# A change to a kernel

A Trainium2 kernel in raw Bass. Each change is traced through the code before it is run; then its result is given, and at the end why.

## The inputs

From the reference program:

~~~python
kernel_name = 'mk_adaln_ffn_d1_seqx_r4_e3c43f'
~~~

The reference program's inputs, by name, type and shape:

~~~text
x: float32 [16, 256, 512]
cond_2048: float32 [16, 512]
L0_cond_W_emb: float32 [512, 1024]
L0_cond_b_emb: float32 [1024]
L0_cond_g_norm: float32 [512]
L0_cond_W_qkv: float32 [512, 1536]
L0_cond_g_q: float32 [32]
L0_cond_g_k: float32 [32]
L0_cond_W_out: float32 [512, 512]
L0_ffn_w_fc: float32 [2048, 512]
L0_ffn_w_proj: float32 [512, 2048]
~~~

## The kernel

This version passes the check below. Parts that the changes do not touch are left out, as marked.

~~~python
from contextlib import ExitStack
import concourse.bass as bass
from concourse import mybir
F32 = mybir.dt.float32
F16 = mybir.dt.float16
BF16 = mybir.dt.bfloat16
ACT = mybir.ActivationFunctionType
ALU = mybir.AluOpType
AX = mybir.AxisListType.X
P = 128
B, N, D = 16, 256, 512
HEADS = 16
DH = D // HEADS
F = 4 * D
TT = N // P
KT = D // P
FT = F // P
HPG = P // DH
GROUPS = HEADS // HPG
QKV_W = 3 * D
EPS = 1e-6
LOGIT_SCALE = DH ** -0.5
UNITS = FT // 2
VW = DH + 1
MROW = 3 * DH
STACK_ROWS = MROW + 1
ROW_COPIES = 4
LO_Q, HI_Q, HI_K, LO_K = range(4)
# ... lines 29 to 32 left out
WQ_SCALE = 64.0
# ... lines 34 to 38 left out
BEHIND = 2
QKV = [[("qkv", n, k) for k in range(KT)] for n in range(4)]
V = [[("v", t, k) for k in range(KT)] for t in range(TT)]
PROJ0, PROJ1 = [[("proj", t, e) for e in range(UNITS)] for t in range(TT)]
FILLER = [QKV[1][0:2], QKV[1][2:4], PROJ1[0:2], PROJ1[2:4],
          PROJ1[4:5], QKV[2][0:2], QKV[2][2:4], PROJ1[5:6],
          QKV[3][0:2], QKV[3][2:4], PROJ1[6:7], PROJ1[7:8],
          V[0][0:3], PROJ0[0:2], V[0][3:4], []]
# ... lines 47 to 53 stand in the diff
FOLD_AT, RMS_AT, RS2_AT, STAT_AT, OUT1_AT = 11, 3, 12, 14, 14
HSQ_AT = {1: (0,), 2: (1,), 3: (2,), 4: (3,), 5: (4,), 6: (5,), 8: (6,), 9: (7,)}
# ... lines 56 to 69 stand in the diff
def nth(b, per, k):
    return b * per + k
def tile_no(t):
    return TT - t
def live(b):
    return b is not None and not (isinstance(b, int) and b < 0)
def stages(i):
    if not isinstance(i, int):
        return i - 2, i - 1, i, i + 1, i + 2
    return tuple(b if 0 <= b < B else None for b in range(i - 2, i + 3))
def first(b):
    return isinstance(b, int) and b == 0
# ... lines 82 to 88 left out
    _, ffn, att, qkv, pre = stages(i)
# ... lines 90 to 99 left out
def adaln_ffn_kernel(nc, x, xT, condT, w_emb, b_emb, g_norm, g_qk, w_qkv, w_out, w_fcT, w_projT, out):
    with ExitStack() as ctx:
        def sb(name, shape, dt=F32):
            return ctx.enter_context(nc.sbuf_tensor(name, shape, dt))
        def bank(name):
            return ctx.enter_context(nc.psum_tensor(name, [P, 512], F32))
        def sem(name):
            return ctx.enter_context(nc.semaphore(name))
        wq_hi = sb("wq_hi", [P, KT, QKV_W], F16)
        wq_lo = sb("wq_lo", [P, KT, QKV_W], F16)
# ... lines 110 to 113 left out
        ident = sb("ident", [P, P])
# ... lines 115 to 117 left out
        cond_sb = sb("cond_sb", [P, KT, B])
        bemb_sb = sb("bemb_sb", [P, 2 * KT])
# ... lines 120 to 122 left out
        mod_a = sb("mod_a", [P, KT, B])
        mod_s = sb("mod_s", [P, KT, B])
        cur_a = sb("cur_a", [P, KT])
# ... lines 126 to 133 stand in the diff
        colsum = sb("colsum", [P, D])
        xT_sb = sb("xT_sb", [P, KT, N])
        xtok = sb("xtok", [P, TT, D])
        xres = sb("xres", [P, TT, D])
        junk = sb("junk", [P, D], BF16)
# ... lines 139 to 164 left out
        xn1 = sb("xn1", [P, TT, D])
        yT_hi = sb("yT_hi", [P, KT, N], F16)
        yT_lo = sb("yT_lo", [P, KT, N], F16)
        hg = sb("hg", [P, UNITS, 512])
        hq = sb("hq", [P, UNITS, 512])
# ... lines 170 to 178 left out
        res = sb("res", [P, D])
        u = xT_sb
        emb_raw = stk[:, :, :, :].rearrange("p h a n -> p (h a n)").bitcast(F32)
# ... lines 182 to 196 stand in the diff
        YT = [T, FB[1]]
        SB = [bank("SA"), bank("SB")]
# ... lines 199 to 208 stand in the diff
        dma_m = sem("dma_m")
        dma_stk = [sem(f"dma_stk{j}") for j in range(HPG)]
        st_out = sem("st_out")
# ... lines 212 to 217 stand in the diff
        s_ones = sem("s_ones")
        wq_h = sem("wq_h")
        wq_l = sem("wq_l")
        wo_i = sem("wo_i")
        wo_h = sem("wo_h")
        s_abs = sem("s_abs")
# ... lines 224 to 231 stand in the diff
        fc_done = sem("fc_done")
        proj_done = sem("proj_done")
# ... lines 234 to 284 left out
        def run(engine, iteration, qkv_weights, first_weights, last_weights):
            iteration(-2)
            qkv_weights()
            iteration(-1)
            first_weights()
            iteration(0)
            last_weights()
            iteration(1)
            iteration(2)
            with engine.Fori(3, B - 2) as i:
                iteration(i)
            iteration(B - 2)
            iteration(B - 1)
            iteration(B)
            iteration(B + 1)
        def piece_bank(b, n):
# ... lines 301 to 346 stand in the diff
                if late is not None:
                    sp.wait_ge(out_r, nth(late, TT, TT))
                    sp.dma_start(out_t[late], xres[:, :, :]).then_inc(st_out, 16)
# ... lines 350 to 357 stand in the diff
                    if att is not None:
                        sp.wait_ge(s_done, nth(att, HEADS, HEADS))
                    else:
                        sp.wait_ge(emb_done, 1)
                    for j in range(HPG):
                        src, dst = slice(DH * j, DH * j + DH), slice(GROUPS * j, GROUPS * j + GROUPS)
                        for w in range(2):
                            sp.dma_start(stk[0:DH, dst, w, :], qkT[src, :, HI_Q + w, :]).then_inc(dma_stk[j], 16)
                        for c, first in ((1, LO_Q), (2, HI_Q)):
# ... lines 367 to 375 stand in the diff
            with sp.Fori(3, B - 2) as i:
                iteration(i)
            for i in range(B - 2, B + 2):
                iteration(i)
            sp.wait_ge(st_out, nth(B - 1, 16, 16))
        @block.gpsimd
        def _(pool):
            pool.memset(ident[:, :], 0.0).then_inc(c_id, 1)
            pool.wait_ge(c_id, 1)
            pool.affine_select(out=ident[:, :], in_=ident[:, :], compare_op=ALU.not_equal, fill=1.0, base=0,
                               pattern=[[-1, P]], channel_multiplier=1).then_inc(c_pool, 1)
# ... lines 387 to 416 stand in the diff
                    for t in range(TT):
# ... lines 418 to 441 left out
                for h in range(HEADS):
# ... lines 443 to 448 left out
                    if qkv is not None and h in square_at(qkv):
                        n = square_at(qkv)[h]
# ... lines 451 to 478 stand in the diff
                pe.wait_ge(s_tern, 8)
                pe.wait_ge(gelu_r, UNITS)
                for k in range(FT):
                    mm = pe.matmul(FB[0][:, :], ones16[:, :], proj_t[:, k, :], start=(k == 0), stop=(k == FT - 1))
                mm.then_inc(s_cs, 1)
            def split_mm(dst, x_hi, x_lo, w_hi, w_lo, first, last):
                pe.matmul(dst, x_hi, w_hi, start=first, stop=False)
                pe.matmul(dst, x_hi, w_lo, start=False, stop=False)
                return pe.matmul(dst, x_lo, w_hi, start=False, stop=last)
            def qkv_mm(dst, t, n, k):
                return split_mm(dst, xn_hi[:, k, t * P:(t + 1) * P], xn_lo[:, k, t * P:(t + 1) * P],
                                wq_hi[:, k, n * D:(n + 1) * D], wq_lo[:, k, n * D:(n + 1) * D],
                                k == 0, k == KT - 1)
            def iteration(i):
                late, ffn, att, qkv, pre = stages(i)
                def open_turn(use):
                    before = turn(i, use)
# ... lines 496 to 501 stand in the diff
                    if k == KT - 1:
                        mm.then_inc(vproj_done, 1)
                def second(b, t, e):
# ... lines 505 to 507 left out
                    for k in range(2 * e, 2 * e + 2):
# ... lines 509 to 511 left out
                        mm = pe.matmul(FB[t][:, :], hs[:, 1, k // 2, col:col + P], proj_t[:, k, :],
                                       start=False, stop=(k == FT - 1))
                    if e == UNITS - 1:
                        mm.then_inc(proj_done, 1)
                def y_turn(t):
# ... lines 517 to 523 left out
                    for k in range(KT):
                        mm = pe.transpose(YT[t][:, k * P:(k + 1) * P], xn1[:, t, k * P:(k + 1) * P], ident[:, :])
# ... lines 526 to 564 left out
                def values(h):
                    g, j = h // HPG, h % HPG
                    pe.wait_ge(plo_r, nth(att, HEADS, h + 1))
                    if h == 0:
                        pe.wait_ge(vlo_r, nth(att, TT, TT))
                    if j == 0 and (g > 0 or live(att - 1)):
                        pe.wait_ge(o_r, nth(att, GROUPS, g) if g else nth(att - 1, GROUPS, GROUPS))
                    for t in range(TT):
                        dst = PV[:, (t * HPG + j) * VW:(t * HPG + j + 1) * VW]
                        for k in range(TT):
                            ph = p_hi[:, h % (BEHIND + 1), k, t * P:(t + 1) * P]
                            pe.matmul(dst, ph, v_hi[:, k, h, :], start=(k == 0), stop=False)
                            pe.matmul(dst[:, 0:DH], ph, v_lo[:, k, h, :], start=False, stop=False)
                            mm = pe.matmul(dst, p_lo[:, h % (BEHIND + 1), k, t * P:(t + 1) * P], v_hi[:, k, h, :],
                                           start=False, stop=(k == TT - 1))
                    mm.then_inc(pv_done, 1)
                def heads_turn(g):
                    pe.wait_ge(o_r, nth(att, GROUPS, g + 1))
                    open_turn(("heads", g))
                    for t in range(TT):
                        mm = pe.transpose(T[:, t * P:(t + 1) * P], o_sb[:, g % 2, t, :], ident[:, :])
                    mm.then_inc(turned, 1)
                def between(item):
                    kind, n, c = item
                    if kind == "qkv" and qkv is not None:
# ... lines 590 to 600 stand in the diff
                                pe.wait_ge(max_r, nth(att, HEADS, HEADS))
                        mm = qkv_mm(piece_bank(qkv, n)[:, :], t, w, c)
                        if c == KT - 1:
                            mm.then_inc(qk_done, 1)
                    if kind == "proj" and ffn is not None:
                        if isinstance(ffn, int) and ffn == 0:
                            if n == 1:
                                pe.wait_ge(s_tern, 8)
                            else:
                                pe.wait_ge(s_cs, 2)
                        second(ffn, n, c)
                    if kind == "v" and qkv is not None:
                        value_proj(n, c)
# ... lines 614 to 647 left out
                for n in range(UNITS):
                    if ffn is not None:
# ... lines 650 to 655 left out
                        for m in range(2):
                            dst = FB[(n + 1) % 2][:, m * N:(m + 1) * N]
                            for k in range(KT):
                                w = fc_t[:, k, (2 * n + m) * P:(2 * n + m + 1) * P]
                                pe.matmul(dst, w, yT_hi[:, k, :], start=(k == 0), stop=False)
                                mm = pe.matmul(dst, w, yT_lo[:, k, :], start=False, stop=(k == KT - 1))
                        mm.then_inc(fc_done, 1)
                    if att is not None and n == 1:
                        group_max(3)
                    if n == MAX_TURN_UNIT and att is not None:
                        pe.wait_ge(max_r, nth(att, HEADS, HEADS))
                        open_turn(("max", 0))
                        for t in range(TT):
                            mm = pe.transpose(T[0:HEADS, t * P:(t + 1) * P], rowmax[:, t, :], ident[:, :])
                        mm.then_inc(turned, 1)
                for item in QKV[0]:
                    between(item)
                for h in range(HEADS):
                    if att is not None:
                        scores(h)
                    if isinstance(i, int) and i == 0 and h == PROJ_SUM_AT:
# ... lines 677 to 682 stand in the diff
                        values(h - BEHIND)
                    kind, n = TURN_AT.get(h, (None, 0))
                    if kind == "piece" and qkv is not None:
                        pe.wait_ge(qkn_r, nth(qkv, 4, n + 1))
                        open_turn(("piece", n))
                        for k in range(KT):
                            mm = pe.transpose(T[:, k * P:(k + 1) * P], qkn[:, n % 2, k * P:(k + 1) * P], ident[:, :])
                        mm.then_inc(turned, 1)
                    if kind == "rms" and pre is not None:
                        pe.wait_ge(rx_r, nth(pre, 1, 1))
                        open_turn(("rms", 0))
                        for t in range(TT):
                            mm = pe.matmul(T[:, t * P:(t + 1) * P], rx[:, t:t + 1].to_broadcast([P, P]),
                                           ident[:, :], start=True, stop=True)
                        mm.then_inc(turned, 1)
                    if kind == "heads" and att is not None:
                        heads_turn(n)
                    if kind == "stats" and ffn is not None:
                        pe.wait_ge(fold_r, nth(ffn, 1, 1))
                        open_turn(("stats", 0))
                        for s in range(2):
                            for t in range(TT):
                                mm = pe.matmul(T[:, s * TT + t:s * TT + t + 1], accf[:, s, t * P:(t + 1) * P],
                                               ones[:, 0:1], start=True, stop=True)
# ... lines 707 to 731 stand in the diff
                    act.wait_ge(cur_s_r, nth(qkv, 1, 1))
# ... lines 733 to 735 left out
                    for k in range(KT):
                        act.activation(xn_hi[:, k, :], u[:, k, :], ACT.Identity, bias=cur_s[:, k:k + 1]
                                       ).then_inc(xhi_r, 1)
                if ffn is not None:
                    for t in range(TT):
                        act.wait_ge(nb1_r, nth(ffn, TT, t + 1))
                        act.activation(xn1[:, t, :], SB[t][:, :], ACT.Identity, bias=nb1[:, t:t + 1],
                                       scale=rs1[:, t:t + 1]).then_inc(xn1_r, 1)
# ... lines 744 to 750 left out
                if pre is not None:
# ... lines 752 to 754 left out
                    for t in range(TT):
                        if t or live(pre - 1):
                            act.wait_ge(ssx_r, nth(pre, TT, t) if t else nth(pre - 1, TT, TT))
                        act.activation(junk[:, :], xtok[:, t, :], ACT.Square, accum_out=ssx[:, t:t + 1]
# ... lines 759 to 767 stand in the diff
                            act.wait_ge(hlo_r, nth(ffn - 1, UNITS, UNITS))
                            act.wait_ge(sumh_r, nth(ffn - 1, UNITS - 1, UNITS - 1))
                        act.activation(hg[:, n, :], FB[(n + 1) % 2][:, :], ACT.Gelu, scale=g_fc16[:, 0:1]
# ... lines 771 to 774 left out
                        act.activation(hs[:, 0, n, :], hg[:, n, :], ACT.Identity, scale=g_inv[:, 0:1]
# ... lines 776 to 778 left out
                for h in range(HEADS):
                    if isinstance(i, int) and i == -1 and WO_AT.get(h) == "hi":
# ... lines 781 to 790 stand in the diff
                        act.activation(src, src, ACT.Exp, scale=LOGIT_SCALE).then_inc(p32_r, 1)
# ... lines 792 to 797 left out
                                       ).then_inc(phi_r, 1)
# ... lines 799 to 804 stand in the diff
                        if n >= 2 or live(qkv - 1):
                            act.wait_ge(ssq_r, nth(qkv, 4, n - 1) if n >= 2 else nth(qkv - 1, 4, 3 + n))
# ... lines 807 to 812 stand in the diff
                        act.wait_ge(turned, turn(i, ("piece", n)) + 1)
# ... lines 814 to 816 left out
                        act.activation(qkT[:, :, (HI_Q, HI_K)[w], t * P:(t + 1) * P], T[:, :].rearrange("p (k n) -> p k n", k=KT),
                                       ACT.Identity, scale=g_k[:, 0:1] if w else 1.0).then_inc(qkhi_r, 1)
# ... lines 819 to 826 left out
            def square_hidden(b, n):
                if live(b - 1) and n == 0:
                    act.wait_ge(sumq_r, nth(b - 1, UNITS - 1, UNITS - 1))
                act.activation(hq[:, n, :], hg[:, n, :], ACT.Square).then_inc(hsq_r, 1)
            def value_hi(b, t):
# ... lines 832 to 834 left out
                act.activation(v_hi[:, t, :, 0:DH], QB[t][:, :].rearrange("p (h d) -> p h d", h=HEADS),
                               ACT.Copy, scale=V_SCALE / QKV_SCALE).then_inc(vhi_r, 1)
# ... lines 837 to 842 left out
            run(act, iteration, qkv_weights, nothing, lambda: act.wait_ge(s_gam, 7))
        @block.vector
        def _(dve):
            dve.wait_ge(ld_const, 64)
# ... lines 847 to 878 stand in the diff
                dve.wait_ge(s_gam, 2 * w + 1)
# ... lines 880 to 889 stand in the diff
                    dve.wait_ge(ld_wo, 16)
                    for k in range(KT):
                        blk = wo_raw[:, k * D + k * P:k * D + (k + 1) * P]
                        dve.tensor_tensor(blk, blk, ident[:, :], ALU.add).then_inc(wo_i, 1)
                if step == "lo":
                    dve.wait_ge(wo_h, 1)
                    dve.scalar_tensor_tensor(wo_lo[:, :, :].rearrange("p k n -> p (k n)"), wo_raw, WO_SCALE,
                                             wo_hi[:, :, :].rearrange("p k n -> p (k n)"), ALU.mult, ALU.subtract
                                             ).then_inc(wo_h, 1)
            def proj_magnitude():
                magnitude(1)
                dve.tensor_scalar(g_fc16[:, :], gam[:, 0:1], 1.0 / XN_SCALE, None, ALU.mult).then_inc(s_gam, 1)
                dve.reciprocal(g_inv[:, :], gam[:, 0:1]).then_inc(s_gam, 1)
# ... lines 903 to 911 stand in the diff
                    dve.wait_ge(cur_s_r, nth(b, 1, 1))
                dve.wait_ge(xhi_r, nth(b, KT, k + 1))
                dve.scalar_tensor_tensor(xn_lo[:, k, :], u[:, k, :], cur_s[:, k:k + 1], xn_hi[:, k, :],
                                         ALU.add, ALU.subtract).then_inc(xlo_r, 1)
            def value_lo(b, t):
                dve.wait_ge(vhi_r, nth(b, TT, t + 1))
                dve.scalar_tensor_tensor(v_lo[:, t, :, :], QB[t][:, :].rearrange("p (h d) -> p h d", h=HEADS),
                                         V_SCALE / QKV_SCALE, v_hi[:, t, :, 0:DH], ALU.mult, ALU.subtract).then_inc(vlo_r, 1)
# ... lines 920 to 927 left out
            def norm_stats(b, t):
                dve.wait_ge(y_done, nth(b, TT, t + 1))
                dve.bn_stats(bn[:, t, :], SB[t][:, :]).then_inc(bn_r, 1)
                dve.wait_ge(c_pool, C_POOL)
# ... lines 932 to 972 left out
            def iteration(i):
# ... lines 974 to 1008 left out
                        input_lo(qkv, k)
# ... lines 1010 to 1017 stand in the diff
                        if live(att - 1):
                            dve.wait_ge(dma_m, nth(att - 1, 16, 16))
                        dve.tensor_scalar(mrow[0:HEADS, :], T[0:HEADS, 0:N], -1.0, None, ALU.mult
                                          ).then_inc(unturned, 1)
                    if ffn is not None:
                        dve.wait_ge(hhi_r, nth(ffn, UNITS, n + 1))
                        dve.scalar_tensor_tensor(hs[:, 1, n, :], hg[:, n, :], g_inv[:, 0:1], hs[:, 0, n, :],
                                                 ALU.mult, ALU.subtract).then_inc(hlo_r, 1)
                    if n == MSX_UNIT and pre is not None:
                        dve.wait_ge(ssx_r, nth(pre, TT, TT))
                        dve.tensor_scalar(msx[:, :], ssx[:, :], 1.0 / D, EPS, ALU.mult, ALU.add).then_inc(msx_r, 1)
                if late is not None:
                    residual(late, 0)
                for h in range(HEADS):
                    if att is not None:
# ... lines 1033 to 1036 left out
                        dve.tensor_tensor(p_lo[:, h % (BEHIND + 1), :, :],
                                          SB[h % 2][:, :].rearrange("p (k n) -> p k n", k=TT),
# ... lines 1039 to 1044 stand in the diff
                        ternary(1, PROJ_AT[h])
                    if isinstance(i, int) and i == 1 and h == COLSUM_AT:
                        dve.wait_ge(s_cs, 1)
                        dve.tensor_copy(colsum[:, :], FB[0][:, :]).then_inc(s_cs, 1)
# ... lines 1049 to 1051 left out
                    if qkv is not None and h in square_at(qkv):
# ... lines 1053 to 1056 left out
                        dve.tensor_reduce(ssq[:, n % 2, :], sq[:, n % 2, :, :], AX, ALU.add).then_inc(ssq_r, 1)
# ... lines 1058 to 1084 left out
                    if kind == "stats" and ffn is not None:
# ... lines 1086 to 1088 left out
                        dve.tensor_scalar(st[:, :, :].rearrange("p s t -> p (s t)"), T[:, 0:2 * TT], 1.0 / F, None,
                                          ALU.mult).then_inc(unturned, 1)
                        dve.wait_ge(unturned, turn(i, ("stats", 0)) + 1)
                        dve.tensor_tensor(st2[:, :], st[:, 0, :], st[:, 0, :], ALU.mult).then_inc(st2_r, 1)
# ... lines 1093 to 1100 left out
                    if h == STAT_AT and ffn is not None:
                        dve.wait_ge(rs2_r, nth(ffn, 1, 1))
                        dve.tensor_scalar(c1[:, :], st[:, 0, :], g_inv[:, 0:1], None, ALU.mult).then_inc(c_r, 1)
                        dve.tensor_scalar(c2[:, :], rs2[:, :], g_both[:, 0:1], None, ALU.mult).then_inc(c_r, 1)
# ... lines 1105 to 1110 left out
                    value_lo(qkv, 0)
                if att is not None:
# ... lines 1113 to 1119 stand in the diff
    import concourse.bacc as bacc
    from concourse.bass_utils import run_bass_kernel_spmd
# ... lines 1122 to 1145 left out
~~~

## The check

Each version is built for the chip and then run in the instruction-level simulator with its race detector on. The run must end, and the outputs must be finite and agree with the reference within bounds. A version can fail by a data race, a semaphore race, a deadlock, NaN or inf, wrong values, a read of memory that it has not written, or a refusal by the build. The simulator fills memory that was never written with NaN and refuses most reads of bytes that still belong to an earlier tile.

## Change 1, to the kernel above

~~~diff
--- before.py
+++ after.py
@@ -47,7 +47,7 @@
 END = V[1][0:1] + [HEADS - 2] + V[1][1:2] + [HEADS - 1] + V[1][2:4]
 SQUARE_AT = {0: 0, 2: 1, 7: 2, 10: 3}
 NORM_AT = {3: 0, 5: 1, 9: 2, 12: 3}
-FIRST_FILLER = {0: QKV[1], 1: QKV[2], 2: QKV[3], 5: V[0][0:2], 6: V[0][2:4]}
+FIRST_FILLER = {0: QKV[1], 1: QKV[2], 2: QKV[3], 5: V[0][0:2], 6: V[0][2:4], 9: V[1][0:2], 10: V[1][2:4]}
 FIRST_SQUARE_AT, FIRST_NORM_AT = {0: 0, 1: 1, 4: 2, 6: 3}, {3: 0, 5: 1, 7: 2, 9: 3}
 TURN_AT = {4: ("piece", 0), 6: ("heads", 0), 7: ("piece", 1), 8: ("rms", 0), 10: ("heads", 1),
            11: ("piece", 2), 12: ("stats", 0), 13: ("piece", 3), 14: ("heads", 2)}
@@ -56,14 +56,14 @@
 SUMS_BEFORE = {0: [("h", n) for n in range(1, 6)], 7: [("h", 6), ("h", 7)] + [("q", n) for n in range(1, 5)],
                10: [("q", n) for n in range(5, 8)]}
 SUMS_AFTER_LOW = 5
-WO_AT = {1: "add", 2: "hi", 8: "lo"}
-FC_ABS_AT = {5: 2, 8: 3, 11: 0, 14: 1}
-PROJ_ABS_AT = {0: 0, 2: 1, 4: 3}
-PROJ_LAST_ABS_AT, PROJ_SUM_AT = 1, 3
-FC_AT = {0: 0, 2: 1, 4: 2, 6: 3}
-VECTOR_LOWS = [(0, 1), (0, 3)]
-POOL_LOWS = [(0, 0), (0, 2), (1, 3), (1, 0), (1, 1), (1, 2)]
-PROJ_AT, PROJ_LOW_AT = {7: 3, 11: 0, 15: 1}, {4: 3, 8: 0, 12: 1}
+MAGIC = 1.5 * 2.0 ** 23
+WO_AT = {9: "add", 10: "hi", 14: "lo"}
+FC_ABS_AT, FC_SUM_AT = {0: 1, 2: 2, 5: 3}, 12
+FC_ROUND_UNIT = {0: 0, 1: 1, 2: 2, 3: 3}
+PROJ_ABS_UNIT, PROJ_ABS_AT, PROJ_SUM_AT = {4: 0, 5: 1}, {1: 2, 3: 3}, 5
+PROJ_ROUND_AT = {7: 0, 9: 1, 11: 2, 13: 3}
+FC_AT, PROJ_AT = {1: 0, 2: 1, 5: 2, 6: 3}, {8: 0, 10: 1, 12: 2, 14: 3}
+WQ_LOW_UNIT = 2
 COLSUM_AT = 1
 def place(h):
     return h % HPG * GROUPS + h // HPG
@@ -126,8 +126,9 @@
         cur_s = sb("cur_s", [P, KT])
         parts = sb("parts", [P, 2, 4])
         gam = sb("gam", [P, 2])
-        thr = sb("thr", [P, 2])
-        nthr = sb("nthr", [P, 2])
+        den = sb("den", [P, 2])
+        inv = sb("inv", [P, 2])
+        magic = sb("magic", [P, 1])
         g_fc16 = sb("g_fc16", [P, 1])
         g_inv = sb("g_inv", [P, 1])
         g_both = sb("g_both", [P, 1])
@@ -182,15 +183,12 @@
         fc_raw = fc_t[:, :, :].rearrange("p k n -> p (k n)").bitcast(F32)
         hs_raw = hs[:, :, :, :].rearrange("p a u n -> p (a u n)").bitcast(F32)
         proj_raw = proj_t[:, :, :].rearrange("p k n -> p (k n)").bitcast(F32)
-        hg_raw = hg[:, 0:4, :].rearrange("p u n -> p (u n)")
-        wq_raw = [buf[:, k * QKV_W:(k + 1) * QKV_W] for buf in (fc_raw, hs_raw) for k in range(2)]
-        wo_raw = hg_raw
-        ffn_raw = [[hs_raw[:, 0:F], hs_raw[:, F:2 * F], proj_raw[:, 0:F], proj_raw[:, F:2 * F]],
-                   [hs_raw[:, 0:F], hs_raw[:, F:2 * F], hg_raw, proj_raw[:, 0:F]]]
-        PROJ_ORDER = (3, 0, 1, 2)
-        low = [buf[:, :, :].rearrange("p k n -> p (k n)").bitcast(F16)[:, 0:F] for buf in (xn1, xres)]
-        def chunk_no(w, k):
-            return 4 * w + (k if w == 0 else PROJ_ORDER.index(k))
+        hg_raw = hg[:, :, :].rearrange("p u n -> p (u n)")
+        hq_raw = hq[:, :, :].rearrange("p u n -> p (u n)")
+        wq_raw = [fc_raw[:, 0:F], fc_raw[:, F:2 * F], hs_raw[:, 0:F]]
+        wo_raw = hg_raw[:, F:2 * F]
+        ffn_raw = [[proj_raw[:, 0:F], proj_raw[:, F:2 * F], hs_raw[:, F:2 * F], hg_raw[:, 0:F]],
+                   [hq_raw[:, 0:F], hq_raw[:, F:2 * F], hs_raw[:, 0:F], hg_raw[:, F:2 * F]]]
         QB = [bank("QA"), bank("QB")]
         T = bank("T")
         FB = [bank("F0"), bank("F1")]
@@ -199,10 +197,11 @@
         PV = bank("PV")
         MB = [[FB[1], PV, QB[0], QB[1]]] * 2 + [[SB[0], PV, QB[0], QB[1]]] * 2
         ld_const = sem("ld_const")
-        ld_emb = sem("ld_emb")
-        ld_wq = [sem(f"ld_wq{k}") for k in range(KT)]
+        ld_emb = [sem(f"ld_emb{k}") for k in range(KT)]
+        ld_wq = [sem(f"ld_wq{w}") for w in range(3)]
         ld_wo = sem("ld_wo")
-        ld_ffn = [sem(f"ld_ffn{k}") for k in range(4)]
+        ld_fc = [sem(f"ld_fc{k}") for k in range(4)]
+        ld_proj = [sem(f"ld_proj{k}") for k in range(4)]
         ld_xT = sem("ld_xT")
         ld_xtok = sem("ld_xtok")
         ld_xres = sem("ld_xres")
@@ -212,6 +211,8 @@
         c_id = sem("c_id")
         c_pool = sem("c_pool")
         emb_done = sem("emb_done")
+        emb_copied = sem("emb_copied")
+        emb_turned = sem("emb_turned")
         s_bemb = sem("s_bemb")
         s_mod = sem("s_mod")
         s_gk = sem("s_gk")
@@ -224,8 +225,8 @@
         s_tot = sem("s_tot")
         s_gam = sem("s_gam")
         s_thr = sem("s_thr")
-        s_lt = sem("s_lt")
-        s_lt_v = sem("s_lt_v")
+        s_round = sem("s_round")
+        s_cut = sem("s_cut")
         s_tern = sem("s_tern")
         s_cs = sem("s_cs")
         y_done = sem("y_done")
@@ -301,46 +302,44 @@
             return SB[n - 2] if first(b) and n >= 2 else QB[n % 2]
         def nothing():
             pass
-        C_POOL = 6
+        C_POOL = 7
         block = ctx.enter_context(nc.Block())
         @block.sync
         def _(sp):
             for dst, src in ((cond_sb[:, :, :], condT.rearrange("(k p) b -> p k b", p=P)),
                              (bemb_sb[:, :], b_emb), (gn_sb[:, :], g_norm), (gqk_sb[:, :], g_qk)):
                 sp.dma_start(dst, src).then_inc(ld_const, 16)
-            sp.dma_start(emb_raw.rearrange("p (k n) -> p k n", k=KT),
-                         w_emb.rearrange("(k p) n -> p k n", p=P)).then_inc(ld_emb, 16)
-            def ffn_weights(ks):
+            for k in range(KT):
+                sp.dma_start(emb_raw[:, k * 2 * D:(k + 1) * 2 * D], w_emb[k * P:(k + 1) * P, :]).then_inc(ld_emb[k], 16)
+            def fc_weights(ks):
                 for k in ks:
-                    if k < 2:
-                        sp.wait_ge(wq_l, KT)
-                    sp.dma_start(ffn_raw[0][k], w_fcT[k * P:(k + 1) * P, :]).then_inc(ld_ffn[k], 16)
-            def proj_weights():
-                for k in (0, 1, 3, 2):
-                    sp.wait_ge(s_tern, (1, 2, 2, 3)[k])
+                    sp.dma_start(ffn_raw[0][k], w_fcT[k * P:(k + 1) * P, :]).then_inc(ld_fc[k], 16)
+            def proj_weights(ks):
+                for k in ks:
                     if k == 2:
+                        sp.wait_ge(wq_l, 3)
+                    if k == 3:
                         sp.wait_ge(wo_h, 2)
                     sp.dma_start(ffn_raw[1][k].rearrange("p (k n) -> p k n", k=KT),
                                  w_projT[k * KT * P:(k + 1) * KT * P, :].rearrange("(k p) n -> p k n", p=P)
-                                 ).then_inc(ld_ffn[k], 16)
+                                 ).then_inc(ld_proj[k], 16)
             def iteration(i):
                 late, ffn, att, qkv, pre = stages(i)
                 if pre is not None:
                     if live(pre - 1):
                         sp.wait_ge(ssx_r, nth(pre - 1, TT, TT))
                     sp.dma_start(xtok[:, :, :], x_t[pre]).then_inc(ld_xtok, 16)
-                if isinstance(i, int) and i == 0:
-                    proj_weights()
                 if isinstance(i, int) and i == -1:
-                    sp.dma_start(wo_raw.rearrange("p (k n) -> p k n", k=KT),
-                                 w_out.rearrange("(k p) n -> p k n", p=P)).then_inc(ld_wo, 16)
-                    ffn_weights((2, 3))
+                    fc_weights((0, 1))
                 if pre is not None:
                     if live(pre - 1):
                         sp.wait_ge(xlo_r, nth(pre - 1, KT, KT))
                     sp.dma_start(xT_sb[:, :, :], xT[pre]).then_inc(ld_xT, 16)
                 if isinstance(i, int) and i == -1:
-                    ffn_weights((0, 1))
+                    fc_weights((2, 3))
+                    sp.dma_start(wo_raw.rearrange("p (k n) -> p k n", k=KT),
+                                 w_out.rearrange("(k p) n -> p k n", p=P)).then_inc(ld_wo, 16)
+                    proj_weights((0, 1, 2))
                 if att is not None:
                     sp.wait_ge(unturned, turn(i, ("max", 0)) + 1)
                     sp.dma_start(stk[MROW:MROW + 1, :, 0, :], mrow[0:HEADS, :]).then_inc(dma_m, 16)
@@ -350,8 +349,6 @@
                 if ffn is not None:
                     if live(ffn - 1):
                         sp.wait_ge(st_out, nth(ffn - 1, 16, 16))
-                    else:
-                        sp.wait_ge(s_tern, 8)
                     sp.dma_start(xres[:, :, :], x_t[ffn]).then_inc(ld_xres, 16)
                 if qkv is not None:
                     sp.wait_ge(unturned, turn(i, ("piece", 3)) + 1)
@@ -367,9 +364,11 @@
                             sp.dma_start(stk[DH * c:DH * c + DH, dst, :, :], qkT[src, :, first:first + 3:2, :]
                                          ).then_inc(dma_stk[j], 16)
             iteration(-2)
-            for k in range(KT):
-                sp.dma_start(wq_raw[k], w_qkv[k * P:(k + 1) * P, :]).then_inc(ld_wq[k], 16)
+            for w in range(3):
+                sp.dma_start(wq_raw[w].rearrange("p (k n) -> p k n", k=KT),
+                             w_qkv[:, w * D:(w + 1) * D].rearrange("(k p) n -> p k n", p=P)).then_inc(ld_wq[w], 16)
             iteration(-1)
+            proj_weights((3,))
             iteration(0)
             iteration(1)
             iteration(2)
@@ -387,30 +386,14 @@
             pool.memset(ones[:, :], 1.0).then_inc(c_pool, 1)
             pool.memset(ones16[:, :], 1.0).then_inc(c_pool, 1)
             pool.memset(half[:, :], -0.5).then_inc(c_pool, 1)
+            pool.memset(magic[:, :], MAGIC).then_inc(c_pool, 1)
             pool.memset(sq[:, :, :, DH:DH + 1], EPS * QKV_SCALE ** 2).then_inc(c_pool, 1)
             pool.memset(v_hi[:, :, :, DH:VW], 1.0).then_inc(c_pool, 1)
             pool.wait_ge(c_pool, C_POOL)
-            def last_weights():
-                for w, k in POOL_LOWS:
-                    if w == 1 and k not in PROJ_LOW_AT.values():
-                        below(1, k)
             def first_weights():
                 pool.wait_ge(emb_done, 1)
                 pool.wait_ge(rqk_r, 4)
                 pool.memset(stk[MROW:STACK_ROWS, :, 1, :], 1.0).then_inc(s_ones, 1)
-                for w, k in POOL_LOWS:
-                    if w == 0:
-                        below(0, k)
-            def below(w, k):
-                done = chunk_no(w, k)
-                pool.wait_ge(ld_ffn[k], 16 * (w + 1))
-                if (w, k) == POOL_LOWS[0]:
-                    pool.wait_ge(s_ones, 1)
-                if (w, k) == POOL_LOWS[0] or done == 4:
-                    pool.wait_ge(s_thr, 2 * (w + 1))
-                if done >= 2:
-                    pool.wait_ge(s_tern, done - 1)
-                pool.tensor_scalar(low[done % 2], ffn_raw[w][k], nthr[:, w:w + 1], None, ALU.is_lt).then_inc(s_lt, 1)
             def iteration(i):
                 late, ffn, att, qkv, pre = stages(i)
                 if ffn is not None:
@@ -451,28 +434,30 @@
                         pool.wait_ge(ssq_r, nth(qkv, 4, n + 1))
                         pool.tensor_tensor(rqk[:, n % 2, :], ssq[:, n % 2, :], half[:, :], ALU.pow
                                            ).then_inc(rqk_r, 1)
-                    if isinstance(i, int) and i == 0 and h in PROJ_LOW_AT:
-                        below(1, PROJ_LOW_AT[h])
                     if h == RMS_AT and pre is not None:
                         pool.wait_ge(msx_r, nth(pre, 1, 1))
                         pool.tensor_tensor(rx[:, :], msx[:, :], half[:, 0:TT], ALU.pow).then_inc(rx_r, 1)
                     if h == RS2_AT and ffn is not None:
                         pool.wait_ge(var2_r, nth(ffn, 1, 1))
                         pool.tensor_tensor(rs2[:, :], var2[:, :], half[:, 0:TT], ALU.pow).then_inc(rs2_r, 1)
-            run(pool, iteration, nothing, first_weights, last_weights)
+            run(pool, iteration, nothing, first_weights, nothing)
         @block.tensor
         def _(pe):
             pe.wait_ge(c_pool, C_POOL)
             pe.wait_ge(ld_const, 64)
-            pe.wait_ge(ld_emb, 16)
             w_emb_sb = emb_raw.rearrange("p (k n) -> p k n", k=KT)
+            for k in range(KT):
+                pe.wait_ge(ld_emb[k], 16)
+                for n in range(2):
+                    mm = pe.matmul(FB[n][0:B, :], cond_sb[:, k, :], w_emb_sb[:, k, n * D:(n + 1) * D],
+                                   start=(k == 0), stop=(k == KT - 1))
+            mm.then_inc(emb_done, 1)
+            pe.wait_ge(emb_copied, 2)
             for m in range(2 * KT):
-                for k in range(KT):
-                    mm = pe.matmul(FB[0][:, m * B:(m + 1) * B], w_emb_sb[:, k, m * P:(m + 1) * P],
-                                   cond_sb[:, k, :], start=(k == 0), stop=(k == KT - 1))
-            mm.then_inc(emb_done, 1)
+                mm = pe.transpose(PV[:, m * B:(m + 1) * B], xn1[0:B, m // KT, m % KT * P:(m % KT + 1) * P],
+                                  ident[0:B, 0:B])
+            mm.then_inc(emb_turned, 1)
             def weight_sums(w):
-                pe.wait_ge(s_mod, 2 * KT)
                 pe.wait_ge(s_abs, 4 * (w + 1))
                 pe.matmul(FB[w][:, 0:4], ones[:, :], parts[:, w, :], start=True, stop=True).then_inc(s_tot, 1)
             def column_sums():
@@ -496,6 +481,8 @@
                     if not (isinstance(before, int) and before == 0):
                         pe.wait_ge(unturned, before)
                 def value_proj(t, k):
+                    if k == 0 and first(qkv):
+                        pe.wait_ge(wq_l, 3)
                     if k == 0:
                         pe.wait_ge(qkn_r, nth(qkv, 4, (1 if first(qkv) else 3) + t))
                     mm = qkv_mm(QB[t][:, :], t, 2, k)
@@ -590,11 +577,9 @@
                         t, w = PIECES[n]
                         if n == 0 and c == 0:
                             pe.wait_ge(xlo_r, nth(qkv, KT, KT))
-                            if isinstance(qkv, int) and qkv == 0:
-                                pe.wait_ge(wq_l, KT)
                         if c == 0:
                             if first(qkv):
-                                pass
+                                pe.wait_ge(wq_l, w + 1)
                             elif n >= 2:
                                 pe.wait_ge(qkn_r, nth(qkv, 4, n - 1))
                             elif att is not None:
@@ -677,6 +662,8 @@
                         weight_sums(1)
                     if isinstance(i, int) and i == 1 and h == COLSUM_AT:
                         column_sums()
+                    if isinstance(i, int) and i == -1 and h == FC_SUM_AT:
+                        weight_sums(0)
                     for item in filler(i, h):
                         between(item)
                     if att is not None and h >= BEHIND:
@@ -707,25 +694,31 @@
                         mm.then_inc(turned, 1)
                 for item in END:
                     if isinstance(item, tuple):
-                        between(item)
+                        if not first(qkv):
+                            between(item)
                     elif att is not None:
                         values(item)
                 if att is not None:
                     heads_turn(GROUPS - 1)
-            run(pe, iteration, nothing, lambda: weight_sums(0), nothing)
+            run(pe, iteration, nothing, nothing, nothing)
         @block.scalar
         def _(act):
             def qkv_weights():
-                for k in range(KT):
-                    act.wait_ge(ld_wq[k], 16)
-                    act.activation(wq_hi[:, k, :], wq_raw[k], ACT.Identity, scale=WQ_SCALE).then_inc(wq_h, 1)
+                for w in range(3):
+                    act.wait_ge(ld_wq[w], 16)
+                    act.activation(wq_hi[:, :, w * D:(w + 1) * D], wq_raw[w].rearrange("p (k n) -> p k n", k=KT),
+                                   ACT.Identity, scale=WQ_SCALE).then_inc(wq_h, 1)
             def magnitudes(w, k):
-                n = 4 * w + ((2, 3, 0, 1), (0, 1, 3, 2))[w][k]
-                act.wait_ge(ld_ffn[k], 16 * (w + 1))
-                if n:
-                    act.wait_ge(s_abs, n)
+                act.wait_ge((ld_fc, ld_proj)[w][k], 16)
+                if w or k:
+                    act.wait_ge(s_abs, 4 * w + k)
                 act.activation(acc[:, :, :].rearrange("p s n -> p (s n)").bitcast(BF16), ffn_raw[w][k], ACT.Abs,
                                accum_out=parts[:, w, k:k + 1]).then_inc(s_abs, 1)
+            def rounded(w, k):
+                act.wait_ge(s_thr, 2 * (w + 1))
+                act.wait_ge(s_abs, 4 * w + 4)
+                act.activation(ffn_raw[w][k], ffn_raw[w][k], ACT.Identity, bias=magic[:, 0:1],
+                               scale=inv[:, w:w + 1]).then_inc(s_round, 1)
             def iteration(i):
                 late, ffn, att, qkv, pre = stages(i)
                 if qkv is not None:
@@ -759,9 +752,13 @@
                                        ).then_inc(ssx_r, 1)
                 if ffn is not None:
                     act.preload_act_table(ACT.Gelu)
+                if isinstance(i, int) and i == -1:
+                    magnitudes(0, 0)
                 for n in range(UNITS):
-                    if isinstance(i, int) and i == 0 and n in PROJ_ABS_AT:
-                        magnitudes(1, PROJ_ABS_AT[n])
+                    if isinstance(i, int) and i == 0 and n in FC_ROUND_UNIT:
+                        rounded(0, FC_ROUND_UNIT[n])
+                    if isinstance(i, int) and i == 0 and n in PROJ_ABS_UNIT:
+                        magnitudes(1, PROJ_ABS_UNIT[n])
                     if ffn is not None:
                         act.wait_ge(fc_done, nth(ffn, UNITS, n + 1))
                         if live(ffn - 1) and n == 0:
@@ -781,10 +778,6 @@
                         act.wait_ge(wo_i, KT)
                         act.activation(wo_hi[:, :, :].rearrange("p k n -> p (k n)"), wo_raw, ACT.Identity,
                                        scale=WO_SCALE).then_inc(wo_h, 1)
-                    if isinstance(i, int) and i == -1 and h in FC_ABS_AT:
-                        magnitudes(0, FC_ABS_AT[h])
-                    if isinstance(i, int) and i == 0 and h == PROJ_LAST_ABS_AT:
-                        magnitudes(1, 2)
                     if att is not None:
                         act.wait_ge(s_done, nth(att, HEADS, h + 1))
                         src = SB[h % 2][:, :]
@@ -799,6 +792,10 @@
                         if ffn is not None:
                             for n in HSQ_AT.get(h, ()):
                                 square_hidden(ffn, n)
+                    if isinstance(i, int) and i == 0 and h in PROJ_ABS_AT:
+                        magnitudes(1, PROJ_ABS_AT[h])
+                    if isinstance(i, int) and i == 0 and h in PROJ_ROUND_AT:
+                        rounded(1, PROJ_ROUND_AT[h])
                     if qkv is not None and h in square_at(qkv):
                         n = square_at(qkv)[h]
                         act.wait_ge(qk_done, nth(qkv, 4, n + 1))
@@ -807,6 +804,8 @@
                         act.activation(sq[:, n % 2, :, 0:DH],
                                        piece_bank(qkv, n)[:, :].rearrange("p (h d) -> p h d", h=HEADS),
                                        ACT.Square, scale=DH ** -0.5).then_inc(qsq_r, 1)
+                    if isinstance(i, int) and i == -1 and h in FC_ABS_AT:
+                        magnitudes(0, FC_ABS_AT[h])
                     kind, n = TURN_AT.get(h, (None, 0))
                     if kind == "piece" and qkv is not None:
                         t, w = PIECES[n]
@@ -847,32 +846,29 @@
             dve.wait_ge(c_pool, C_POOL)
             dve.tensor_tensor(g_k[:, :], gqk_sb[:, 0:1], gqk_sb[:, 1:2], ALU.mult).then_inc(s_gk, 1)
             dve.tensor_scalar(bemb_sb[:, 0:KT], bemb_sb[:, 0:KT], 1.0, None, ALU.add).then_inc(s_bemb, 1)
+            dve.wait_ge(emb_done, 1)
+            for n in range(2):
+                dve.tensor_copy(xn1[0:B, n, :], FB[n][0:B, :]).then_inc(emb_copied, 1)
+            dve.wait_ge(s_bemb, 1)
+            dve.wait_ge(emb_turned, 1)
             for k in range(KT):
-                dve.wait_ge(wq_h, k + 1)
-                dve.scalar_tensor_tensor(wq_lo[:, k, :], wq_raw[k], WQ_SCALE, wq_hi[:, k, :], ALU.mult, ALU.subtract
-                                         ).then_inc(wq_l, 1)
-            dve.wait_ge(s_bemb, 1)
-            dve.wait_ge(emb_done, 1)
-            for k in range(KT):
-                dve.tensor_scalar(mod_a[:, k, :], FB[0][:, k * B:(k + 1) * B], bemb_sb[:, k:k + 1],
+                dve.tensor_scalar(mod_a[:, k, :], PV[:, k * B:(k + 1) * B], bemb_sb[:, k:k + 1],
                                   gn_sb[:, k:k + 1], ALU.add, ALU.mult).then_inc(s_mod, 1)
-                dve.tensor_scalar(mod_s[:, k, :], FB[0][:, (KT + k) * B:(KT + k + 1) * B],
+                dve.tensor_scalar(mod_s[:, k, :], PV[:, (KT + k) * B:(KT + k + 1) * B],
                                   bemb_sb[:, KT + k:KT + k + 1], None, ALU.add).then_inc(s_mod, 1)
             dve.wait_ge(s_mod, 2 * KT)
+            def wq_low(w):
+                dve.wait_ge(wq_h, w + 1)
+                dve.scalar_tensor_tensor(wq_lo[:, :, w * D:(w + 1) * D], wq_raw[w].rearrange("p (k n) -> p k n", k=KT),
+                                         WQ_SCALE, wq_hi[:, :, w * D:(w + 1) * D], ALU.mult, ALU.subtract
+                                         ).then_inc(wq_l, 1)
+            wq_low(0)
             def ternary(w, k):
-                done = chunk_no(w, k)
                 dst = fc_t[:, k, :] if w == 0 else proj_t[:, 4 * k:4 * k + 4, :].rearrange("p k n -> p (k n)")
-                if (w, k) in VECTOR_LOWS:
-                    dve.wait_ge(ld_ffn[k], 16 * (w + 1))
-                    if done >= 2:
-                        dve.wait_ge(s_tern, done - 1)
-                    dve.tensor_scalar(low[done % 2], ffn_raw[w][k], nthr[:, w:w + 1], None, ALU.is_lt
-                                      ).then_inc(s_lt_v, 1)
-                    dve.wait_ge(s_lt_v, VECTOR_LOWS.index((w, k)) + 1)
-                else:
-                    dve.wait_ge(s_lt, POOL_LOWS.index((w, k)) + 1)
-                dve.scalar_tensor_tensor(dst, ffn_raw[w][k], thr[:, w:w + 1], low[done % 2], ALU.is_gt,
-                                         ALU.subtract).then_inc(s_tern, 1)
+                dve.wait_ge(s_round, 4 * w + k + 1)
+                dve.tensor_scalar(dst, ffn_raw[w][k], MAGIC, 1.0, ALU.subtract, ALU.min).then_inc(s_cut, 1)
+                dve.wait_ge(s_cut, 4 * w + k + 1)
+                dve.tensor_scalar(dst, dst, -1.0, None, ALU.max).then_inc(s_tern, 1)
             def magnitude(w):
                 dve.wait_ge(s_tot, w + 1)
                 dve.tensor_reduce(gam[:, w:w + 1], FB[w][:, 0:4], AX, ALU.add).then_inc(s_gam, 1)
@@ -880,10 +876,9 @@
                 dve.tensor_scalar(gam[:, w:w + 1], gam[:, w:w + 1], 1.0 / (D * F), None, ALU.mult
                                   ).then_inc(s_gam, 1)
                 dve.wait_ge(s_gam, 2 * w + 2)
-                dve.tensor_scalar(thr[:, w:w + 1], gam[:, w:w + 1], EPS, 0.5, ALU.add, ALU.mult
-                                  ).then_inc(s_thr, 1)
+                dve.tensor_scalar(den[:, w:w + 1], gam[:, w:w + 1], EPS, None, ALU.add).then_inc(s_thr, 1)
                 dve.wait_ge(s_thr, 2 * w + 1)
-                dve.tensor_scalar(nthr[:, w:w + 1], thr[:, w:w + 1], -1.0, None, ALU.mult).then_inc(s_thr, 1)
+                dve.reciprocal(inv[:, w:w + 1], den[:, w:w + 1]).then_inc(s_thr, 1)
                 dve.wait_ge(s_thr, 2 * w + 2)
             def out_weights(step):
                 if step == "add":
@@ -903,9 +898,6 @@
                 dve.scalar_tensor_tensor(g_both[:, :], gam[:, 0:1], -1.0, gam[:, 1:2], ALU.mult, ALU.mult
                                          ).then_inc(s_gam, 1)
             def last_weights():
-                for k in PROJ_ORDER:
-                    if k not in PROJ_AT.values():
-                        ternary(1, k)
                 dve.wait_ge(s_gam, 7)
             def input_lo(b, k):
                 if k == 0:
@@ -1010,8 +1002,9 @@
                 if late is not None:
                     result(late, 0)
                 for n in range(UNITS):
-                    if isinstance(i, int) and i == 0 and n in FC_AT:
-                        ternary(0, FC_AT[n])
+                    if isinstance(i, int) and i == -1 and n == WQ_LOW_UNIT:
+                        wq_low(1)
+                        wq_low(2)
                     maxes(MAX_BEFORE_LOW[n])
                     if n == MAX_TURN_UNIT and att is not None:
                         dve.wait_ge(turned, turn(i, ("max", 0)) + 1)
@@ -1039,6 +1032,10 @@
                                           p_hi[:, h % (BEHIND + 1), :, :], ALU.subtract).then_inc(plo_r, 1)
                     if isinstance(i, int) and i == -1 and h in WO_AT:
                         out_weights(WO_AT[h])
+                    if isinstance(i, int) and i == -1 and h == FC_SUM_AT:
+                        magnitude(0)
+                    if isinstance(i, int) and i == 0 and h in FC_AT:
+                        ternary(0, FC_AT[h])
                     if isinstance(i, int) and i == 0 and h == PROJ_SUM_AT:
                         proj_magnitude()
                     if isinstance(i, int) and i == 0 and h in PROJ_AT:
@@ -1113,7 +1110,7 @@
                     heads_lo(att, GROUPS - 1)
                 if qkv is not None:
                     value_lo(qkv, 1)
-            run(dve, iteration, nothing, lambda: magnitude(0), last_weights)
+            run(dve, iteration, nothing, nothing, last_weights)
 def kernel(x, cond_2048, L0_cond_W_emb, L0_cond_b_emb, L0_cond_g_norm, L0_cond_W_qkv, L0_cond_g_q, L0_cond_g_k,
            L0_cond_W_out, L0_ffn_w_fc, L0_ffn_w_proj):
     import numpy as np
~~~

### Trace

1. Hunks in order.
- Constants: `FIRST_FILLER` gains V[1] at h=9,10; new `MAGIC`, schedule tables and `WQ_LOW_UNIT`; the LOWS lists go.
- Tiles: `thr`, `nthr` become `den`, `inv`, `magic`.
- Aliases: raw weights now sit in fc_t, proj_t, hs, hg and hq; `low` goes.
- Semaphores: `ld_emb[4]`, `ld_wq[3]`, `ld_fc`, `ld_proj`, `emb_copied`, `emb_turned`, `s_round`, `s_cut`.
- `C_POOL` goes from 6 to 7. SP loads are reordered; the `s_tern` wait before xres goes.
- Pool: `below` goes, with its `s_ones` wait.
- PE: the embedding is computed transposed through FB[0], FB[1], xn1 and PV; `weight_sums` loses its `s_mod` wait; `wq_l` waits go per third; END is skipped for the first qkv.
- ACT: `rounded`, moved `magnitudes`. DVE: `wq_low`, new `ternary`, reciprocal in `magnitude`.

2. Pool constants. Increments of `c_pool`: affine_select, ones, ones16, half, magic, sq, v_hi. That is 7, equal to `C_POOL = 7`. ACT reads `magic` after `s_thr`, which DVE raises after its own `c_pool` wait, so the memset precedes it.

3. Embedding. `emb_raw` holds KT*2D = 4096 floats; chunk k is 1024 of them, each with its own semaphore. PE does `FB[n][0:B, :]`, lhsT [128,16], rhs [128,512]: one bank each, k=0 starts, k=3 stops, and the two open groups sit in different banks. DVE waits `emb_done`, copies into `xn1[0:B, n, :]`, and PE waits `emb_copied` 2. Transposes m=0..7 take [16,128] with `ident[0:B,0:B]` to PV columns 16m..16m+15. m=0..3 come from n=0 (scale), m=4..7 from n=1 (shift), matching `(KT + k) * B` in DVE. FB is read out before PE passes `emb_copied`, so the dropped `s_mod` wait leaves FB[0] safe. Is PV overwritten early? PE's first later PV use belongs to att=0, after `pe.wait_ge(xlo_r, ...)` for qkv 0, which DVE raises after `dve.wait_ge(s_mod, 2 * KT)`. ACT's first xn1 write (i=1) follows `nb1_r` from DVE, which had passed `emb_turned`.

4. QKV weights. `wq_raw[w]` is F = 2048 = KT*D floats. ACT raises `wq_h` to w+1 after `ld_wq[w]`; DVE waits it and raises `wq_l`. `wq_low(0)` stands before DVE's iteration(-2): does that block? SP issues the wq loads after its iteration(-2), whose `live(pre - 1)` waits are off, and PE's embedding comes before on DVE. ACT's iteration(-2) only has the pre work visible. No cycle shows. `wq_low(1)` and `(2)` run at unit 2 of i=-1. PE waits `w + 1` at c==0, and `value_proj` waits 3 at k==0, all after the DVE point that can be reached without those products. The wq_hi writes are covered because DVE waited `wq_h`.

5. V[1] for the first qkv. PE h=9 runs V[1][0:2], h=10 the rest; k=3 raises `vproj_done`. QB[1] held piece 1; `qkn_r` 2 comes from DVE at h=5 by `FIRST_NORM_AT`. END skips tuples only when `first(qkv)`, so V[1] runs once. `value_lo(qkv, 1)` still comes at the end.

6. Raw weight storage. hs, hg, hq, proj_t and fc_t each give 4096 floats, two slots of 2048.
- fc 0,1 go to proj_raw and fc 3 to hg first half, all fresh; fc 2 goes to hs second half, disjoint from `wq_raw[2]` in the first half.
- wo goes to hg second half. proj 0,1 go to hq.
- proj 2 overwrites `wq_raw[2]` after `wq_l` 3, which also implies the ACT reads ended.
- proj 3 overwrites wo_raw after `wo_h` 2: ACT's read gave 1, DVE's low gave 2.
- Ternary fc k writes fc_t, formerly `wq_raw[0]` and `[1]`, both consumed by i=-1.
- Ternary proj k writes proj_t, whose fc 0,1 raw were last read by DVE at i=0 h=1 and 2, before h=8; each read is closed by the `s_cut` wait.

7. Does ACT overwrite hg or hs at i=1 while ternary(1,3) (DVE h=14, i=0) still reads? `s_gam` 7 comes at h=5, so it does not cover this. But ACT's first Gelu waits `fc_done`, and ACT waited `nb1_r` of ffn=0 earlier in i=1; DVE produces that after h=14, past its `s_cut` 8 wait. Ordered; hq squares are later still. The xres load no longer needs `s_tern`, since `low` no longer lives in xres.

8. Magnitudes by hand. i=-1 ACT: (0,0) before the units, (0,1) h=0, (0,2) h=2, (0,3) h=5; `s_abs` 1..4. PE h=12 waits 4, sums in FB[0]; DVE h=12 reads `s_tot` 1, raises `s_thr` 1,2. i=0 ACT: rounded 0..3 in units 0..3 (`s_round` 1..4), magnitudes (1,0), (1,1) in units 4,5, (1,2) h=1, (1,3) h=3; waits 4,5,6,7 match. PE h=5 waits 8, writes FB[1]; the row maxima that use FB[1] ended before the max turn's `max_r` wait. DVE h=5 raises `s_thr` 4 and `s_gam` to 7 in all. ACT h=7 waits `s_thr` 4.

9. Is there a cycle at h=5? PE's weight_sums(1) follows scores(5), which needs low parts of earlier heads only; ACT's h=3 work needs s_done of head 3. DVE h=5 needs s_tot, which PE gives before values(3). ACT h=7 then proceeds. Ternary fc at h=1,2,5,6 finds `s_round` ready; proj at 8,10,12,14 follows ACT rounds at 7,9,11,13. `ld_proj[3]` is issued after SP's iteration(-1), whose piece-3 wait PE, ACT and DVE reach on their own. At i=-1, DVE h=9 waits `ld_wo`, issued after ssx_r and xlo_r only; ACT h=10 follows `wo_i`.

10. Arithmetic. ACT gives w*inv + 1.5*2^23 in fp32, as the Trainium skill's ScalarE page describes one fused multiply-add, so the sum rounds to an integer. DVE subtracts MAGIC, takes min 1, then max -1 after `s_cut`. Integers of this size are exact in a 2-byte float. It equals the threshold at half of gam+EPS except at ties.

11. The removed Pool wait on `s_ones`. Does the reader of the stk ones row still have an order? Formerly `below` carried the memset's completion to DVE through s_lt. The scores code that reads stk is left out, and any wait on `s_ones` there is unseen. The semaphore is still raised, so a direct waiter is plausible, but no printed line shows it. This stays the open place.

12. Other legality: `den` and `inv` are [P,2] and `magic` is [P,1] in SBUF, read as [P,1] columns, with each written before use; growth is 4 bytes of data. PSUM reads on DVE take one PSUM input. No printed line uses a removed name.

13. Forecast: everything printed closes. The riskiest new access is proj 2 loaded over `wq_raw[2]`, closed by `sp.wait_ge(wq_l, 3)`. The residue is a race on the stk ones row if `s_ones` has no other waiter. A pass is expected.

Verdict before the run: it passes the check (chance of passing: 75 in 100).

### Result

The version passed the check. It also gave the right result on a Trainium2 chip.

## Why change 1 passed

A near version failed with a semaphore race:

~~~text
SemaphoreRace: SP (I-74) increments semaphore 109:ld_ffn0 from 16 to 32 and is not ordered after Activation (I-5043)'s wait for it >= 16, which can be met by SP (I-67) (incremented it to 16) and also by this update: on hardware the wait may pass after either.
~~~

From that version to this one:

~~~diff
--- before.py
+++ after.py
@@ -201,5 +201,6 @@
         ld_wq = [sem(f"ld_wq{w}") for w in range(3)]
         ld_wo = sem("ld_wo")
-        ld_ffn = [sem(f"ld_ffn{k}") for k in range(4)]
+        ld_fc = [sem(f"ld_fc{k}") for k in range(4)]
+        ld_proj = [sem(f"ld_proj{k}") for k in range(4)]
         ld_xT = sem("ld_xT")
         ld_xtok = sem("ld_xtok")
@@ -313,5 +314,5 @@
             def fc_weights(ks):
                 for k in ks:
-                    sp.dma_start(ffn_raw[0][k], w_fcT[k * P:(k + 1) * P, :]).then_inc(ld_ffn[k], 16)
+                    sp.dma_start(ffn_raw[0][k], w_fcT[k * P:(k + 1) * P, :]).then_inc(ld_fc[k], 16)
             def proj_weights(ks):
                 for k in ks:
@@ -322,5 +323,5 @@
                     sp.dma_start(ffn_raw[1][k].rearrange("p (k n) -> p k n", k=KT),
                                  w_projT[k * KT * P:(k + 1) * KT * P, :].rearrange("(k p) n -> p k n", p=P)
-                                 ).then_inc(ld_ffn[k], 16)
+                                 ).then_inc(ld_proj[k], 16)
             def iteration(i):
                 late, ffn, att, qkv, pre = stages(i)
@@ -709,5 +710,5 @@
                                    ACT.Identity, scale=WQ_SCALE).then_inc(wq_h, 1)
             def magnitudes(w, k):
-                act.wait_ge(ld_ffn[k], 16 * (w + 1))
+                act.wait_ge((ld_fc, ld_proj)[w][k], 16)
                 if w or k:
                     act.wait_ge(s_abs, 4 * w + k)
~~~

The weak place is the early projection loads. In `proj_weights`, k=0 and k=1 now go to `hq_raw` with no wait of their own, after the fc loads and the `w_out` load, and k=2 waits only `wq_l` 3; none of these follows ACT's reads in `magnitudes(0, k)`. What keeps it right is one semaphore per load: `ld_fc[k]` and `ld_proj[k]` each take a single 16, and `act.wait_ge((ld_fc, ld_proj)[w][k], 16)` can be met by that load alone.

The near version put both loads on `ld_ffn[k]`. Its message names `ld_ffn0`: SP I-74 takes it from 16 to 32, unordered after Activation I-5043's wait for 16, which I-67 was meant to satisfy. By the code these are the `w_projT` load, the wait in `magnitudes(0, 0)` and the `w_fcT` load.

The message states the rule. The Trainium skill's DMA page gives the chip reason: with two DMAs in flight on one semaphore, early engine completions of the second can fill the count before the first has landed.

The kernel before the change also shared `ld_ffn[k]`. There `sp.wait_ge(s_tern, (1, 2, 2, 3)[k])` held each projection load until at least the first fc chunk had been made ternary. That comes after ACT's waits in all four `magnitudes(0, k)`, through `s_abs` 4 and `s_thr`.

The trace in hindsight. The forecast was right. One sentence of step 10 is too exact: it says the result equals the threshold except at ties. `inv` is a rounded reciprocal, so a weight very close to the threshold can also fall on the other side. At an exact tie, rounding to even gives 0, as the old strict compares did. The counts recompute: `c_pool` 7, `s_abs` waits 4 to 7 for the projection, `s_gam` 7.

The deciding property was never tested, though. Step 6 placed projection chunks 0 and 1 in hq and step 8 counted `s_abs`, but no step asked whether two unordered loads share a counter; step 1 merely listed the new names.

Steps 9 and 11 rested partly on left-out lines: the body of `scores`, and the reader of the ones row in `stk`. The pass settles the doubt of step 11 for the checker: no race was reported on that row. The chip gave the right result, but that run alone does not prove the order.

To carry over. When loads are moved earlier and the wait that separated two loads on one semaphore goes away, check that no wait can be met by the wrong load: use one semaphore per load in flight, or a wait that orders the second load after the first one's completion or after its consumer's wait, or let each wait on the semaphore ask for the total of its loads, as the waits for `ld_const` 64 do here.
